# Moving the transposes of x off the tensor engine: SBUF block moves by DMA plus 32×32 vector-engine transposes, with the ordering reworked around them

A Trainium2 kernel in raw Bass, reviewed for correctness before it was run.

## The reference

~~~python
import numpy as np
import jax
import jax.numpy as jnp
def _softmax(x, axis=-1):
    return jax.nn.softmax(x, axis=axis)
def _gelu(x):
    return jax.nn.gelu(x, approximate=True)
def _silu(x):
    return jax.nn.silu(x)
def _sigmoid(x):
    return jax.nn.sigmoid(x)
def _layernorm(x, axis=-1, eps=1e-05):
    m = jnp.mean(x, axis=axis, keepdims=True)
    v = jnp.var(x, axis=axis, keepdims=True)
    return (x - m) / jnp.sqrt(v + eps)
def _scatter_add(tgt, idx, src, axis=0):
    return tgt.at[idx].add(src)
def _segment_sum(src, seg, n):
    return jax.ops.segment_sum(src, seg, n)
kernel_name = 'mk_cond_resid_d1_seqx_r2_372cbf'
def setup_inputs(seed: int=0):
    np.random.seed(seed)
    _w = jnp.asarray
    def _rec_inputs():
        import jax
        import jax.numpy as jnp
        _rk = jax.random.key(seed)
        x = -0.0003929 + 0.9999 * jax.random.normal(jax.random.fold_in(_rk, 1), (128, 128, 512), jnp.float32)
        _lenS = 128 - jax.random.randint(jax.random.fold_in(_rk, 7), (128,), 0, max(1, 128 // 4) + 1, jnp.int32)
        _lenS2 = 128 - jax.random.randint(jax.random.fold_in(_rk, 8), (128,), 0, max(1, 128 // 4) + 1, jnp.int32)
        cond_1024 = 0.00782532 + 1.00527 * jax.random.normal(jax.random.fold_in(_rk, 11), (128, 512), jnp.float32)
        return (x, cond_1024)
    x, cond_1024 = _rec_inputs()
    def _L0_cond_setup():
        import jax, jax.numpy as jnp
        import numpy as np
        EPS = 1e-08
        key = jax.random.key(seed)
        ks = jax.random.split(key, 8)
        B, S, D, H = (8, 1024, 512, 512)
        scale = 1.0 / np.sqrt(D)
        return {'input_seq': jax.random.normal(ks[0], (B, S, D), dtype=jnp.float32), 'initial_hidden': jax.random.normal(ks[1], (B, H), dtype=jnp.float32), 'W_f': jax.random.normal(ks[2], (H, D), dtype=jnp.float32) * scale, 'b_f': jnp.zeros((H,), dtype=jnp.float32), 'W_i': jax.random.normal(ks[3], (H, D), dtype=jnp.float32) * scale, 'b_i': jnp.zeros((H,), dtype=jnp.float32), 'W_h': jax.random.normal(ks[4], (H, D), dtype=jnp.float32) * scale, 'b_h': jnp.zeros((H,), dtype=jnp.float32)}
    _L0_cond_all = _L0_cond_setup()
    _L0_cond_in = {k: v for k, v in _L0_cond_all.items() if k in ('W_f', 'b_f', 'W_i', 'b_i', 'W_h', 'b_h')}
    del _L0_cond_all
    return {'x': x, 'cond_1024': cond_1024, 'L0_cond_W_f': _L0_cond_in['W_f'], 'L0_cond_b_f': _L0_cond_in['b_f'], 'L0_cond_W_i': _L0_cond_in['W_i'], 'L0_cond_b_i': _L0_cond_in['b_i'], 'L0_cond_W_h': _L0_cond_in['W_h'], 'L0_cond_b_h': _L0_cond_in['b_h']}
def reference(x, cond_1024, L0_cond_W_f, L0_cond_b_f, L0_cond_W_i, L0_cond_b_i, L0_cond_W_h, L0_cond_b_h):
    import jax
    import jax.numpy as jnp
    def _L0_cond_ref(input_seq, initial_hidden, W_f, b_f, W_i, b_i, W_h, b_h):
        import jax, jax.numpy as jnp
        import numpy as np
        EPS = 1e-08
        forget_gate = jax.nn.sigmoid(jnp.einsum('bsd,hd->bsh', input_seq, W_f) + b_f)
        input_gate = jax.nn.sigmoid(jnp.einsum('bsd,hd->bsh', input_seq, W_i) + b_i)
        gate_sum = forget_gate + input_gate + EPS
        forget_norm = forget_gate / gate_sum
        input_norm = input_gate / gate_sum
        candidate = jnp.einsum('bsd,hd->bsh', input_seq, W_h) + b_h
        new_info = input_norm * candidate
        log_ret = jnp.log(forget_norm + EPS)
        log_cumprod = jnp.cumsum(log_ret, axis=1)
        B, _, H = log_cumprod.shape
        padded = jnp.concatenate([jnp.zeros((B, 1, H), dtype=log_cumprod.dtype), log_cumprod], axis=1)
        scaling = jnp.exp(log_cumprod[:, -1:, :] - padded[:, :-1, :])
        hidden = jnp.cumsum(scaling * new_info, axis=1)
        hidden = hidden + jnp.exp(log_cumprod) * initial_hidden[:, None, :]
        return hidden
    x = x + _L0_cond_ref(x, cond_1024, L0_cond_W_f, L0_cond_b_f, L0_cond_W_i, L0_cond_b_i, L0_cond_W_h, L0_cond_b_h)
    return x
_drawn_inputs = setup_inputs
def setup_inputs(seed=0):
    import zlib
    import numpy as np
    out = dict(_drawn_inputs(seed))
    spreads = {'L0_cond_b_f': (0.0, 2.0), 'L0_cond_b_i': (0.0, 2.0), 'L0_cond_b_h': (0.0, 2.0)}
    factors = {'L0_cond_W_f': 3.734, 'L0_cond_W_i': 3.713}
    for name, (base, spread) in spreads.items():
        noise = np.random.default_rng([zlib.crc32(name.encode()), seed]).standard_normal(out[name].shape)
        drawn = base * np.exp(spread * noise) if base else spread * noise
        out[name] = jnp.asarray(drawn.astype(out[name].dtype))
    for name, factor in factors.items():
        out[name] = (out[name] * factor).astype(out[name].dtype)
    return out
~~~

## The kernel before

This version passed the check below.

~~~python
from contextlib import ExitStack
import concourse.bass as bass
from concourse import mybir
P = 128
F32 = mybir.dt.float32
F32R = mybir.dt.float32r
ALU = mybir.AluOpType
ACT = mybir.ActivationFunctionType
BATCH, TIME, DIM = 128, 128, 512
HIDDEN = 512
GB = 4
GROUPS = BATCH // GB
TOK = GB * TIME
KC = DIM // P
HC = HIDDEN // P
PAD = TIME + 1
SLOTS = 4
EPS = 1e-8
FORGET, INPUT, CAND = range(3)
assert TIME == P and TOK == 512 and GROUPS % SLOTS == 0 and KC == HC == GB == 4
def build(nc, x, cond, w_f, b_f, w_i, b_i, w_h, b_h, out):
    ctx = ExitStack()
    with ctx:
        def sb(name, shape, dt=F32):
            return ctx.enter_context(nc.sbuf_tensor(name, shape, dt))
        def bank(name):
            return ctx.enter_context(nc.psum_tensor(name, [P, TOK], F32))
        def sem(name):
            return ctx.enter_context(nc.semaphore(name))
        x_tile = [sb(f"x_tile{s}", [P, GB, DIM]) for s in range(SLOTS)]
        xt_high = [sb(f"xt_high{s}", [P, KC, TOK], F32R) for s in range(2)]
        xt_low = [sb(f"xt_low{s}", [P, KC, TOK], F32R) for s in range(2)]
        wt_high = sb("wt_high", [P, 3, KC, HIDDEN], F32R)
        wt_low = sb("wt_low", [P, 3, KC, HIDDEN], F32R)
        forget = sb("forget", [P, HC, TOK])
        inp = sb("inp", [P, HC, TOK])
        norm = sb("norm", [P, HC, TOK])
        info = sb("info", [P, HC, TOK])
        log_ret = sb("log_ret", [P, HC, GB * PAD])
        cum_log = sb("cum_log", [P, HC, GB * PAD])
        decay = sb("decay", [P, HC, TOK])
        scaled = sb("scaled", [P, HC, TOK])
        keep_pad = sb("keep_pad", [P, GB * PAD])
        keep = sb("keep", [P, TOK])
        ident = sb("ident", [P, P])
        eps = sb("eps", [P, 1])
        cond_rows = sb("cond_rows", [BATCH, HIDDEN])
        cond_t = sb("cond_t", [P, HC, BATCH])
        cond_group = sb("cond_group", [P, HC, GB])
        bias_rows = sb("bias_rows", [3 * HC, P])
        bias = sb("bias", [P, 3 * HC])
        last_decay = x_tile[GROUPS % SLOTS]
        w_rows = [forget, inp, norm]
        logit_bank = [[bank(f"logits{s}_{k}") for k in range(3)] for s in range(2)]
        xt_bank = bank("xt_bank")
        ht_bank = bank("ht_bank")
        w_banks = [*logit_bank[1], ht_bank]
        first_banks = [xt_bank, *logit_bank[0]]
        last_banks = [ht_bank, *logit_bank[0]]
        x_loaded = [sem(f"x_loaded{s}") for s in range(SLOTS)]
        stored = [sem(f"stored{s}") for s in range(SLOTS)]
        last_stored = [sem(f"last_stored{b}") for b in range(GB)]
        w_loaded = [sem(f"w_loaded{h}") for h in range(HC)]
        small_loaded = [sem("bias_loaded"), sem("cond_loaded")]
        consts_zeroed = sem("consts_zeroed")
        ident_ready = sem("ident_ready")
        consts_ready = sem("consts_ready")
        small_transposed = sem("small_transposed")
        small_ready = sem("small_ready")
        w_transposed = sem("w_transposed")
        w_high_ready = sem("w_high_ready")
        w_low_ready = sem("w_low_ready")
        xt_ready = sem("xt_ready")
        x_high_ready = sem("x_high_ready")
        x_low_ready = sem("x_low_ready")
        logits_ready = [sem(f"logits_ready{k}") for k in range(3)]
        forget_ready = sem("forget_ready")
        input_ready = sem("input_ready")
        gate_sum_ready = sem("gate_sum_ready")
        cand_gated = sem("cand_gated")
        log_sum_ready = sem("log_sum_ready")
        recip_ready = sem("recip_ready")
        forget_normed = sem("forget_normed")
        info_ready = sem("info_ready")
        log_ret_ready = sem("log_ret_ready")
        cum_log_ready = sem("cum_log_ready")
        scaling_ready = sem("scaling_ready")
        cond_group_ready = sem("cond_group_ready")
        info_scaled = sem("info_scaled")
        info_summed = sem("info_summed")
        hidden_ready = sem("hidden_ready")
        ht_ready = sem("ht_ready")
        out_ready = sem("out_ready")
        def quarters(it, k, more=0):
            return it * (4 * SLOTS) + (4 * k + more)
        def decay_of(last_group):
            return last_decay if last_group else decay
        def seg(t, h):
            return t[:, h, :].rearrange("p (b s) -> p b s", s=PAD)
        block = ctx.enter_context(nc.Block())
        @block.sync
        def _(sp):
            def load(it, k):
                s = k % SLOTS
                first = it * (SLOTS * GB) + k * GB
                sp.dma_start(
                    x_tile[s][:, :, :], x[bass.ds(first, GB), :, :].rearrange("b s d -> s b d")
                ).then_inc(x_loaded[s], 16)
            def store(it, k):
                s = k % SLOTS
                first = it * (SLOTS * GB) + k * GB
                sp.wait_ge(out_ready, quarters(it, k, 4))
                sp.dma_start(
                    out[bass.ds(first, GB), :, :].rearrange("b s d -> s b d"), x_tile[s][:, :, :]
                ).then_inc(stored[s], 16)
            def store_last(it, k):
                for b in range(GB):
                    sp.wait_ge(out_ready, quarters(it, k, b + 1))
                    sp.dma_start(
                        out[GB * (it * SLOTS + k) + b, :, :], x_tile[k % SLOTS][:, b, :]
                    ).then_inc(last_stored[b], 16)
            def period(it, k, more):
                store(it, k - 1)
                if more:
                    sp.wait_ge(stored[(k - 1) % SLOTS], it * 16 + 16 * ((k - 1) // SLOTS + 1))
                    load(it, k + SLOTS - 1)
            def load_weights(h):
                for rows, w in zip(w_rows, (w_f, w_i, w_h)):
                    sp.dma_start(
                        rows[:, h, :], w[h * P : (h + 1) * P, :]
                    ).then_inc(w_loaded[h], 16)
            load_weights(0)
            load(0, 0)
            for k, b in enumerate((b_f, b_i, b_h)):
                sp.dma_start(
                    bias_rows[k * HC : (k + 1) * HC, :], b.rearrange("(c p) -> c p", p=P)
                ).then_inc(small_loaded[0], 16)
            for h in range(1, HC):
                load_weights(h)
            sp.dma_start(cond_rows[:, :], cond).then_inc(small_loaded[1], 16)
            for k in range(1, SLOTS):
                load(0, k)
            with sp.Fori(0, GROUPS // SLOTS - 1) as it:
                for k in range(1, SLOTS + 1):
                    period(it, k, True)
            for k in range(1, SLOTS):
                period(GROUPS // SLOTS - 1, k, False)
            store_last(GROUPS // SLOTS - 1, SLOTS - 1)
            for s in range(SLOTS):
                sp.wait_ge(stored[s], 16 * (GROUPS // SLOTS - (s == SLOTS - 1)))
            for b in range(GB):
                sp.wait_ge(last_stored[b], 16)
        @block.gpsimd
        def _(pool):
            nc.gpsimd.memset(ident[:, :], 0.0).then_inc(consts_zeroed, 1)
            pool.wait_ge(consts_zeroed, 1)
            nc.gpsimd.affine_select(
                out=ident[:, :], in_=ident[:, :], compare_op=ALU.not_equal, fill=1.0,
                base=0, pattern=[[-1, P]], channel_multiplier=1,
            ).then_inc(ident_ready, 1)
            def sum_gates(it, k, h, first=False):
                pool.wait_ge(input_ready, quarters(it, k, h + 1))
                if not first:
                    pool.wait_ge(info_ready, quarters(it, k, h - 3))
                nc.gpsimd.tensor_tensor(
                    norm[:, h, :], forget[:, h, :], inp[:, h, :], ALU.add
                ).then_inc(gate_sum_ready, 1)
            def take_cond(it, k, first=False):
                if first:
                    pool.wait_ge(small_ready, 2)
                else:
                    pool.wait_ge(hidden_ready, quarters(it, k))
                nc.gpsimd.tensor_copy(
                    cond_group[:, :, :], cond_t[:, :, bass.ds(it * (SLOTS * GB) + k * GB, GB)]
                ).then_inc(cond_group_ready, 1)
            def period(it, k, first=False):
                sum_gates(it, k, 0, first)
                sum_gates(it, k, 1, first)
                take_cond(it, k, first)
                sum_gates(it, k, 2, first)
                sum_gates(it, k, 3, first)
            period(0, 0, first=True)
            with pool.Fori(0, GROUPS // SLOTS - 1) as it:
                for k in range(1, SLOTS + 1):
                    period(it, k)
            for k in range(1, SLOTS):
                period(GROUPS // SLOTS - 1, k)
        @block.scalar
        def _(act):
            def split_high(it, k, c, source=xt_bank):
                act.wait_ge(xt_ready, quarters(it, k, c + 1))
                nc.scalar.copy(xt_high[k % 2][:, c, :], source[:, :]).then_inc(x_high_ready, 1)
            def recurrence(it, k, split, chunks=range(HC), last_group=False):
                decay = decay_of(last_group)
                nc.scalar.preload_act_table_set("natural_log_exp_and_others")
                for h in chunks:
                    act.wait_ge(gate_sum_ready, quarters(it, k, h + 1))
                    nc.scalar.activation(
                        norm[:, h, :], norm[:, h, :], ACT.Ln, bias=eps[:, 0:1]
                    ).then_inc(log_sum_ready, 1)
                for h in chunks:
                    act.wait_ge(log_sum_ready, quarters(it, k, h + 1))
                    nc.scalar.activation(
                        norm[:, h, :], norm[:, h, :], ACT.Exp, scale=-1.0
                    ).then_inc(recip_ready, 1)
                if split:
                    split_high(it, k + 2, 0)
                for h in chunks:
                    act.wait_ge(forget_normed, quarters(it, k, h + 1))
                    nc.scalar.activation(
                        seg(log_ret, h)[:, :, 1:PAD],
                        forget[:, h, :].rearrange("p (b s) -> p b s", s=TIME),
                        ACT.Ln, bias=eps[:, 0:1],
                    ).then_inc(log_ret_ready, 1)
                if last_group:
                    act.wait_ge(hidden_ready, quarters(it, k))
                    act.wait_ge(stored[GROUPS % SLOTS], 16 * (GROUPS // SLOTS))
                else:
                    act.wait_ge(ht_ready, quarters(it, k))
                for h in chunks:
                    act.wait_ge(cum_log_ready, quarters(it, k, h + 1))
                    cum = seg(cum_log, h)
                    nc.scalar.activation(
                        decay[:, h, :].rearrange("p (b s) -> p b s", s=TIME), cum[:, :, 1:PAD], ACT.Exp
                    )
                    for b in range(GB):
                        last = nc.scalar.activation(
                            scaled[:, h, b * TIME : (b + 1) * TIME], cum[:, b, 0:TIME],
                            ACT.Exp, bias=cum[:, b, TIME:PAD], scale=-1.0,
                        )
                    last.then_inc(scaling_ready, 1)
                    if split and h == 1:
                        split_high(it, k + 2, 1)
            def gates(it, k, split, chunks=range(HC)):
                nc.scalar.preload_act_table_set("sigmoid_and_others")
                for h in chunks:
                    for kind, gate, ready in ((FORGET, forget, forget_ready), (INPUT, inp, input_ready)):
                        act.wait_ge(logits_ready[kind], quarters(it, k, h + 1))
                        nc.scalar.activation(
                            gate[:, h, :], logit_bank[h % 2][kind][:, :], ACT.Sigmoid,
                            bias=bias[:, kind * HC + h : kind * HC + h + 1],
                        ).then_inc(ready, 1)
                    if split and h in (1, 2):
                        split_high(it, k + 1, h + 1)
            def weights_high(h):
                for kind in range(3):
                    n = 3 * h + kind
                    act.wait_ge(w_transposed, n + 1)
                    nc.scalar.copy(
                        wt_high[:, kind, :, h * P : (h + 1) * P],
                        w_banks[n % len(w_banks)][:, :].rearrange("p (c u) -> p c u", u=P),
                    ).then_inc(w_high_ready, 1)
            weights_high(0)
            for c in range(KC):
                split_high(0, 0, c, first_banks[c])
            weights_high(1)
            act.wait_ge(small_transposed, 1)
            nc.scalar.copy(bias[:, :], logit_bank[0][CAND][:, 0 : 3 * HC]).then_inc(small_ready, 1)
            weights_high(2)
            weights_high(3)
            act.wait_ge(small_transposed, 2)
            nc.scalar.copy(cond_t[:, :, :], xt_bank[:, :]).then_inc(small_ready, 1)
            for c in range(2):
                split_high(0, 1, c)
            act.wait_ge(small_ready, 1)
            act.wait_ge(consts_ready, 4)
            act.wait_ge(w_transposed, 3 * HC)
            gates(0, 0, True)
            with act.Fori(0, GROUPS // SLOTS - 1) as it:
                for k in range(1, SLOTS + 1):
                    recurrence(it, k - 1, True)
                    gates(it, k, True)
            last_it = GROUPS // SLOTS - 1
            for k in range(1, SLOTS - 1):
                recurrence(last_it, k - 1, True)
                gates(last_it, k, True)
            recurrence(last_it, SLOTS - 2, False)
            for chunks in ((0, 1), (2, 3)):
                gates(last_it, SLOTS - 1, False, chunks)
                recurrence(last_it, SLOTS - 1, False, chunks, last_group=True)
        @block.vector
        def _(dve):
            def split_low(it, k, c, source=xt_bank):
                dve.wait_ge(x_high_ready, quarters(it, k, c + 1))
                nc.vector.tensor_tensor(
                    xt_low[k % 2][:, c, :], source[:, :], xt_high[k % 2][:, c, :].bitcast(F32),
                    ALU.subtract,
                ).then_inc(x_low_ready, 1)
            def gate_candidate(it, k, h):
                dve.wait_ge(input_ready, quarters(it, k, h + 1))
                dve.wait_ge(logits_ready[CAND], quarters(it, k, h + 1))
                nc.vector.scalar_tensor_tensor(
                    info[:, h, :], logit_bank[h % 2][CAND][:, :],
                    bias[:, CAND * HC + h : CAND * HC + h + 1], inp[:, h, :], ALU.add, ALU.mult,
                ).then_inc(cand_gated, 1)
            def norm_forget(it, k, h):
                dve.wait_ge(recip_ready, quarters(it, k, h + 1))
                nc.vector.tensor_tensor(
                    forget[:, h, :], forget[:, h, :], norm[:, h, :], ALU.mult
                ).then_inc(forget_normed, 1)
            def norm_info(it, k, h):
                dve.wait_ge(cand_gated, quarters(it, k, h + 1))
                nc.vector.tensor_tensor(
                    info[:, h, :], info[:, h, :], norm[:, h, :], ALU.mult
                ).then_inc(info_ready, 1)
            def sum_logs(it, k, h):
                dve.wait_ge(log_ret_ready, quarters(it, k, h + 1))
                nc.vector.tensor_tensor_scan(
                    cum_log[:, h, :], keep_pad[:, :], log_ret[:, h, :], 0.0, ALU.mult, ALU.add
                ).then_inc(cum_log_ready, 1)
            def scale_info(it, k, h):
                dve.wait_ge(scaling_ready, quarters(it, k, h + 1))
                dve.wait_ge(info_ready, quarters(it, k, h + 1))
                nc.vector.tensor_tensor(
                    info[:, h, :], info[:, h, :], scaled[:, h, :], ALU.mult
                ).then_inc(info_scaled, 1)
            def sum_info(it, k, h):
                dve.wait_ge(info_scaled, quarters(it, k, h + 1))
                nc.vector.tensor_tensor_scan(
                    scaled[:, h, :], keep[:, :], info[:, h, :], 0.0, ALU.mult, ALU.add
                ).then_inc(info_summed, 1)
            def add_initial(it, k, h, last_group=False):
                decay = decay_of(last_group)
                dve.wait_ge(info_summed, quarters(it, k, h + 1))
                for b in range(GB):
                    t = slice(b * TIME, (b + 1) * TIME)
                    last = nc.vector.scalar_tensor_tensor(
                        decay[:, h, t], decay[:, h, t], cond_group[:, h, b : b + 1],
                        scaled[:, h, t], ALU.mult, ALU.add,
                    )
                last.then_inc(hidden_ready, 1)
            def add_x(it, k, b, source=ht_bank):
                dve.wait_ge(ht_ready, quarters(it, k, b + 1))
                nc.vector.tensor_tensor(
                    x_tile[k % SLOTS][:, b, :], source[:, :], x_tile[k % SLOTS][:, b, :], ALU.add
                ).then_inc(out_ready, 1)
            def period(it, k, split=True, last=False):
                for h in range(HC):
                    norm_forget(it, k - 1, h)
                if split:
                    split_low(it, k + 1, 0)
                for h in range(HC):
                    norm_info(it, k - 1, h)
                    sum_logs(it, k - 1, h)
                dve.wait_ge(cond_group_ready, it * SLOTS + k)
                scale_info(it, k - 1, 0)
                scale_info(it, k - 1, 1)
                if split:
                    split_low(it, k + 1, 1)
                sum_info(it, k - 1, 0)
                sum_info(it, k - 1, 1)
                add_initial(it, k - 1, 0)
                scale_info(it, k - 1, 2)
                add_initial(it, k - 1, 1)
                sum_info(it, k - 1, 2)
                scale_info(it, k - 1, 3)
                gate_candidate(it, k, 0)
                sum_info(it, k - 1, 3)
                add_initial(it, k - 1, 2)
                add_initial(it, k - 1, 3)
                gate_candidate(it, k, 1)
                if last:
                    half_recurrence(it, k, 0, (0, 1, 2, 3))
                    half_recurrence(it, k, 2, ())
                    return
                if split:
                    split_low(it, k + 1, 2)
                gate_candidate(it, k, 2)
                if split:
                    split_low(it, k + 1, 3)
                add_x(it, k - 1, 0)
                add_x(it, k - 1, 1)
                add_x(it, k - 1, 2)
                gate_candidate(it, k, 3)
                add_x(it, k - 1, 3)
            def half_recurrence(it, k, h, added):
                added = iter(added)
                def add_next():
                    for b in added:
                        add_x(it, k - 1, b)
                        return
                norm_forget(it, k, h)
                norm_forget(it, k, h + 1)
                for n in (h, h + 1):
                    if h:
                        gate_candidate(it, k, n)
                    sum_logs(it, k, n)
                for n in (h, h + 1):
                    norm_info(it, k, n)
                    add_next()
                dve.wait_ge(cond_group_ready, it * SLOTS + (k + 1))
                for n in (h, h + 1):
                    scale_info(it, k, n)
                    sum_info(it, k, n)
                    add_initial(it, k, n, last_group=True)
                    add_next()
            nc.vector.memset(keep_pad[:, :], 1.0).then_inc(consts_ready, 1)
            nc.vector.memset(keep[:, :], 1.0).then_inc(consts_ready, 1)
            nc.vector.memset(eps[:, :], EPS).then_inc(consts_ready, 1)
            nc.vector.memset(
                log_ret[:, :, :].rearrange("p h (b s) -> p (h b) s", s=PAD)[:, :, 0:1], 0.0
            ).then_inc(consts_ready, 1)
            dve.wait_ge(consts_ready, 2)
            nc.vector.memset(
                keep_pad[:, :].rearrange("p (b s) -> p b s", s=PAD)[:, :, 0:1], 0.0
            ).then_inc(consts_ready, 1)
            nc.vector.memset(
                keep[:, :].rearrange("p (b s) -> p b s", s=TIME)[:, :, 0:1], 0.0
            ).then_inc(consts_ready, 1)
            def weights_low(h):
                for kind in range(3):
                    n = 3 * h + kind
                    dve.wait_ge(w_high_ready, n + 1)
                    w = (slice(None), kind, slice(None), slice(h * P, (h + 1) * P))
                    nc.vector.tensor_tensor(
                        wt_low[w], w_banks[n % len(w_banks)][:, :].rearrange("p (c u) -> p c u", u=P),
                        wt_high[w].bitcast(F32), ALU.subtract,
                    ).then_inc(w_low_ready, 1)
            weights_low(0)
            for c in range(KC):
                split_low(0, 0, c, first_banks[c])
            for h in range(1, HC):
                weights_low(h)
            for c in range(2):
                split_low(0, 1, c)
            dve.wait_ge(consts_ready, 6)
            dve.wait_ge(small_ready, 1)
            gate_candidate(0, 0, 0)
            gate_candidate(0, 0, 1)
            split_low(0, 1, 2)
            gate_candidate(0, 0, 2)
            split_low(0, 1, 3)
            gate_candidate(0, 0, 3)
            with dve.Fori(0, GROUPS // SLOTS - 1) as it:
                for k in range(1, SLOTS + 1):
                    period(it, k)
            last_it = GROUPS // SLOTS - 1
            period(last_it, 1)
            period(last_it, 2)
            period(last_it, 3, split=False, last=True)
            for b in range(GB):
                add_x(last_it, SLOTS - 1, b, last_banks[b])
        @block.tensor
        def _(pe):
            def transpose_x(it, k, c, into=xt_bank):
                if c == 0:
                    pe.wait_ge(x_loaded[k % SLOTS], it * 16 + 16 * (k // SLOTS + 1))
                if k:
                    pe.wait_ge(x_low_ready, quarters(it, k, c))
                for b in range(GB):
                    last = nc.tensor.transpose(
                        into[:, b * TIME : (b + 1) * TIME],
                        x_tile[k % SLOTS][:, b, c * P : (c + 1) * P], ident[:, :],
                    )
                last.then_inc(xt_ready, 1)
            def transpose_hidden(it, k, b):
                if b == 0:
                    pe.wait_ge(hidden_ready, quarters(it, k, HC))
                if b:
                    pe.wait_ge(out_ready, quarters(it, k, b))
                for h in range(HC):
                    last = nc.tensor.transpose(
                        ht_bank[:, h * P : (h + 1) * P],
                        decay[:, h, b * TIME : (b + 1) * TIME], ident[:, :],
                    )
                last.then_inc(ht_ready, 1)
            def project(it, k, h, kind, first=False, part=(0, 1, 2, 3)):
                if h == 0 and kind == FORGET:
                    pe.wait_ge(x_low_ready, quarters(it, k, KC))
                if first and h == 0:
                    pe.wait_ge(w_low_ready, kind + 1)
                if first and h == 1:
                    pe.wait_ge(w_low_ready, 3 * HC)
                if part[0] == 0 and (not first or h >= 2):
                    freed = (forget_ready, input_ready, cand_gated)[kind]
                    pe.wait_ge(freed, quarters(it, k, h - 1))
                high, low = xt_high[k % 2], xt_low[k % 2]
                units = slice(h * P, (h + 1) * P)
                for c in part:
                    for n, (w, xt) in enumerate(((wt_high, high), (wt_high, low), (wt_low, high))):
                        last = nc.tensor.matmul(
                            logit_bank[h % 2][kind][:, :], w[:, kind, c, units], xt[:, c, :],
                            start=c == 0 and n == 0, stop=c == KC - 1 and n == 2,
                        )
                if part[-1] == KC - 1:
                    last.then_inc(logits_ready[kind], 1)
            def period(it, k, split=True):
                for h in range(HC):
                    project(it, k, h, FORGET)
                    if split and h != 1:
                        transpose_x(it, k + 1, h)
                    if h == 3:
                        transpose_hidden(it, k - 1, 0)
                    project(it, k, h, INPUT)
                    if h == 3:
                        transpose_hidden(it, k - 1, 1)
                        project(it, k, h, CAND, part=(0, 1))
                        transpose_hidden(it, k - 1, 2)
                        project(it, k, h, CAND, part=(2, 3))
                        transpose_hidden(it, k - 1, 3)
                    else:
                        project(it, k, h, CAND)
                    if split and h == 0:
                        transpose_x(it, k + 1, 1)
            def transpose_weights(h):
                pe.wait_ge(w_loaded[h], 48)
                for kind in range(3):
                    n = 3 * h + kind
                    if n >= len(w_banks):
                        pe.wait_ge(w_low_ready, n - len(w_banks) + 1)
                    for c in range(KC):
                        last = nc.tensor.transpose(
                            w_banks[n % len(w_banks)][:, c * P : (c + 1) * P],
                            w_rows[kind][:, h, c * P : (c + 1) * P], ident[:, :],
                        )
                    last.then_inc(w_transposed, 1)
            pe.wait_ge(ident_ready, 1)
            transpose_weights(0)
            for c in range(KC):
                transpose_x(0, 0, c, first_banks[c])
            transpose_weights(1)
            pe.wait_ge(x_low_ready, KC)
            pe.wait_ge(small_loaded[0], 48)
            nc.tensor.transpose(
                logit_bank[0][CAND][:, 0 : 3 * HC], bias_rows[:, :], ident[0 : 3 * HC, 0 : 3 * HC]
            ).then_inc(small_transposed, 1)
            project(0, 0, 0, FORGET, first=True)
            transpose_weights(2)
            project(0, 0, 0, INPUT, first=True)
            transpose_weights(3)
            pe.wait_ge(small_loaded[1], 16)
            for h in range(HC):
                last = nc.tensor.transpose(
                    xt_bank[:, h * BATCH : (h + 1) * BATCH],
                    cond_rows[:, h * P : (h + 1) * P], ident[:, :],
                )
            last.then_inc(small_transposed, 1)
            pe.wait_ge(small_ready, 1)
            project(0, 0, 0, CAND, first=True)
            pe.wait_ge(small_ready, 2)
            transpose_x(0, 1, 0)
            for h in range(1, HC):
                project(0, 0, h, FORGET, first=True)
                transpose_x(0, 1, h)
                project(0, 0, h, INPUT, first=True)
                project(0, 0, h, CAND, first=True)
            with pe.Fori(0, GROUPS // SLOTS - 1) as it:
                for k in range(1, SLOTS + 1):
                    period(it, k)
            last_it = GROUPS // SLOTS - 1
            period(last_it, 1)
            period(last_it, 2)
            k = SLOTS - 1
            for h in range(2):
                for kind in (FORGET, INPUT, CAND):
                    project(last_it, k, h, kind)
            for h in range(2, HC):
                project(last_it, k, h, FORGET)
                transpose_hidden(last_it, k - 1, 2 * h - 4)
                project(last_it, k, h, INPUT)
                transpose_hidden(last_it, k - 1, 2 * h - 3)
            for h in range(2, HC):
                project(last_it, k, h, CAND)
            pe.wait_ge(cand_gated, quarters(last_it, k, HC))
            pe.wait_ge(out_ready, quarters(last_it, k))
            for h in range(HC):
                if h >= HC - 2:
                    pe.wait_ge(hidden_ready, quarters(last_it, k, h + 1))
                elif h == 0:
                    pe.wait_ge(hidden_ready, quarters(last_it, k, HC - 2))
                for b in range(GB):
                    last = nc.tensor.transpose(
                        last_banks[b][:, h * P : (h + 1) * P],
                        last_decay[:, h, b * TIME : (b + 1) * TIME], ident[:, :],
                    )
                    if h == HC - 1:
                        last.then_inc(ht_ready, 1)
_INS = ["x", "cond_1024", "L0_cond_W_f", "L0_cond_b_f", "L0_cond_W_i", "L0_cond_b_i", "L0_cond_W_h", "L0_cond_b_h"]
def kernel(**inputs):
    import numpy as _np
    import concourse.bacc as _bacc
    from concourse import mybir as _mybir
    from concourse.bass_utils import run_bass_kernel_spmd as _run
    nc = _bacc.Bacc("TRN2", target_bir_lowering=False, num_devices=1)
    arrays, args = {}, []
    for name in _INS:
        a = _np.ascontiguousarray(inputs[name])
        arrays[f"in_{name}_dram"] = a
        args.append(nc.dram_tensor(f"in_{name}_dram", a.shape, _mybir.dt.from_np(a.dtype), kind="ExternalInput").ap())
    args.append(nc.dram_tensor("out_0_dram", (BATCH, TIME, DIM), F32, kind="ExternalOutput").ap())
    build(nc, *args)
    r = _run(nc, [arrays], core_ids=[0])
    return r.results[0]["out_0_dram"]
~~~

## The change

The change takes the per-group transposes of `x` away from TensorE, so that after group 0 it runs only projections and hidden-state transposes. `move_blocks` uses 16 SBUF-to-SBUF DMAs per group to place 32×32 blocks in double-buffered `x_blocks`. One VectorE transpose per 128-feature chunk then yields the full transpose in `xt_bank`. The high/low splits, the candidate gating and the prologue's cond transpose are moved to fit, and new waits replace orderings that TensorE program order used to give.

~~~diff
--- before.py
+++ after.py
@@ -12,8 +12,9 @@
 GROUPS = BATCH // GB
 TOK = GB * TIME
 KC = DIM // P
 HC = HIDDEN // P
+SQ = 32
 PAD = TIME + 1
 SLOTS = 4
 EPS = 1e-8
 FORGET, INPUT, CAND = range(3)
@@ -27,8 +28,9 @@
             return ctx.enter_context(nc.psum_tensor(name, [P, TOK], F32))
         def sem(name):
             return ctx.enter_context(nc.semaphore(name))
         x_tile = [sb(f"x_tile{s}", [P, GB, DIM]) for s in range(SLOTS)]
+        x_blocks = [sb(f"x_blocks{s}", [P, GB * KC, TIME]) for s in range(2)]
         xt_high = [sb(f"xt_high{s}", [P, KC, TOK], F32R) for s in range(2)]
         xt_low = [sb(f"xt_low{s}", [P, KC, TOK], F32R) for s in range(2)]
         wt_high = sb("wt_high", [P, 3, KC, HIDDEN], F32R)
         wt_low = sb("wt_low", [P, 3, KC, HIDDEN], F32R)
@@ -59,8 +61,9 @@
         last_banks = [ht_bank, *logit_bank[0]]
         x_loaded = [sem(f"x_loaded{s}") for s in range(SLOTS)]
         stored = [sem(f"stored{s}") for s in range(SLOTS)]
         last_stored = [sem(f"last_stored{b}") for b in range(GB)]
+        blocks_loaded = [sem(f"blocks_loaded{s}") for s in range(2)]
         w_loaded = [sem(f"w_loaded{h}") for h in range(HC)]
         small_loaded = [sem("bias_loaded"), sem("cond_loaded")]
         consts_zeroed = sem("consts_zeroed")
         ident_ready = sem("ident_ready")
@@ -105,8 +108,18 @@
                 first = it * (SLOTS * GB) + k * GB
                 sp.dma_start(
                     x_tile[s][:, :, :], x[bass.ds(first, GB), :, :].rearrange("b s d -> s b d")
                 ).then_inc(x_loaded[s], 16)
+            def move_blocks(it, k):
+                rows = x_tile[k % SLOTS][:, :, :].rearrange("s b (c a d) -> s (b c) a d", c=KC, d=SQ)
+                blocks = x_blocks[k % 2]
+                sp.wait_ge(x_loaded[k % SLOTS], it * 16 + 16 * (k // SLOTS + 1))
+                for a in range(P // SQ):
+                    for t in range(TIME // SQ):
+                        sp.dma_start(
+                            blocks[a * SQ : (a + 1) * SQ, :, t * SQ : (t + 1) * SQ],
+                            rows[t * SQ : (t + 1) * SQ, :, a, :],
+                        ).then_inc(blocks_loaded[k % 2], 16)
             def store(it, k):
                 s = k % SLOTS
                 first = it * (SLOTS * GB) + k * GB
                 sp.wait_ge(out_ready, quarters(it, k, 4))
@@ -119,8 +132,10 @@
                     sp.dma_start(
                         out[GB * (it * SLOTS + k) + b, :, :], x_tile[k % SLOTS][:, b, :]
                     ).then_inc(last_stored[b], 16)
             def period(it, k, more):
+                if more or k < SLOTS - 2:
+                    move_blocks(it, k + 2)
                 store(it, k - 1)
                 if more:
                     sp.wait_ge(stored[(k - 1) % SLOTS], it * 16 + 16 * ((k - 1) // SLOTS + 1))
                     load(it, k + SLOTS - 1)
@@ -139,8 +154,11 @@
                 load_weights(h)
             sp.dma_start(cond_rows[:, :], cond).then_inc(small_loaded[1], 16)
             for k in range(1, SLOTS):
                 load(0, k)
+            move_blocks(0, 1)
+            move_blocks(0, 2)
+            sp.wait_ge(xt_ready, 2 * KC)
             with sp.Fori(0, GROUPS // SLOTS - 1) as it:
                 for k in range(1, SLOTS + 1):
                     period(it, k, True)
             for k in range(1, SLOTS):
@@ -187,8 +205,10 @@
                 period(GROUPS // SLOTS - 1, k)
         @block.scalar
         def _(act):
             def split_high(it, k, c, source=xt_bank):
+                if c == 0 and k >= 2:
+                    act.wait_ge(logits_ready[CAND], quarters(it, k - 1))
                 act.wait_ge(xt_ready, quarters(it, k, c + 1))
                 nc.scalar.copy(xt_high[k % 2][:, c, :], source[:, :]).then_inc(x_high_ready, 1)
             def recurrence(it, k, split, chunks=range(HC), last_group=False):
                 decay = decay_of(last_group)
@@ -239,10 +259,12 @@
                         nc.scalar.activation(
                             gate[:, h, :], logit_bank[h % 2][kind][:, :], ACT.Sigmoid,
                             bias=bias[:, kind * HC + h : kind * HC + h + 1],
                         ).then_inc(ready, 1)
-                    if split and h in (1, 2):
-                        split_high(it, k + 1, h + 1)
+                        if split and h == 3 and kind == FORGET:
+                            split_high(it, k + 1, 3)
+                    if split and h == 2:
+                        split_high(it, k + 1, 2)
             def weights_high(h):
                 for kind in range(3):
                     n = 3 * h + kind
                     act.wait_ge(w_transposed, n + 1)
@@ -258,9 +280,9 @@
             nc.scalar.copy(bias[:, :], logit_bank[0][CAND][:, 0 : 3 * HC]).then_inc(small_ready, 1)
             weights_high(2)
             weights_high(3)
             act.wait_ge(small_transposed, 2)
-            nc.scalar.copy(cond_t[:, :, :], xt_bank[:, :]).then_inc(small_ready, 1)
+            nc.scalar.copy(cond_t[:, :, :], logit_bank[0][CAND][:, :]).then_inc(small_ready, 1)
             for c in range(2):
                 split_high(0, 1, c)
             act.wait_ge(small_ready, 1)
             act.wait_ge(consts_ready, 4)
@@ -279,14 +301,27 @@
                 gates(last_it, SLOTS - 1, False, chunks)
                 recurrence(last_it, SLOTS - 1, False, chunks, last_group=True)
         @block.vector
         def _(dve):
-            def split_low(it, k, c, source=xt_bank):
+            def transpose_x(it, k, c):
+                if c == 0:
+                    n = 16 * (P // SQ) * (TIME // SQ)
+                    dve.wait_ge(blocks_loaded[k % 2], it * (2 * n) + n * ((k + 1) // 2))
+                nc.vector.transpose(
+                    xt_bank[:, :].rearrange("p (b s) -> p b s", s=TIME),
+                    x_blocks[k % 2][:, :, :].rearrange("p (b c) s -> p b c s", c=KC)[:, :, c, :],
+                ).then_inc(xt_ready, 1)
+            def split_low(it, k, c, source=xt_bank, after=True):
                 dve.wait_ge(x_high_ready, quarters(it, k, c + 1))
                 nc.vector.tensor_tensor(
                     xt_low[k % 2][:, c, :], source[:, :], xt_high[k % 2][:, c, :].bitcast(F32),
                     ALU.subtract,
                 ).then_inc(x_low_ready, 1)
+                if after:
+                    if c < KC - 1:
+                        transpose_x(it, k, c + 1)
+                    else:
+                        transpose_x(it, k + 1, 0)
             def gate_candidate(it, k, h):
                 dve.wait_ge(input_ready, quarters(it, k, h + 1))
                 dve.wait_ge(logits_ready[CAND], quarters(it, k, h + 1))
                 nc.vector.scalar_tensor_tensor(
@@ -333,9 +368,9 @@
                 dve.wait_ge(ht_ready, quarters(it, k, b + 1))
                 nc.vector.tensor_tensor(
                     x_tile[k % SLOTS][:, b, :], source[:, :], x_tile[k % SLOTS][:, b, :], ALU.add
                 ).then_inc(out_ready, 1)
-            def period(it, k, split=True, last=False):
+            def period(it, k, split=True, last=False, more=True):
                 for h in range(HC):
                     norm_forget(it, k - 1, h)
                 if split:
                     split_low(it, k + 1, 0)
@@ -344,32 +379,30 @@
                     sum_logs(it, k - 1, h)
                 dve.wait_ge(cond_group_ready, it * SLOTS + k)
                 scale_info(it, k - 1, 0)
                 scale_info(it, k - 1, 1)
-                if split:
-                    split_low(it, k + 1, 1)
                 sum_info(it, k - 1, 0)
                 sum_info(it, k - 1, 1)
                 add_initial(it, k - 1, 0)
                 scale_info(it, k - 1, 2)
                 add_initial(it, k - 1, 1)
+                gate_candidate(it, k, 0)
                 sum_info(it, k - 1, 2)
                 scale_info(it, k - 1, 3)
-                gate_candidate(it, k, 0)
                 sum_info(it, k - 1, 3)
                 add_initial(it, k - 1, 2)
                 add_initial(it, k - 1, 3)
+                if split:
+                    split_low(it, k + 1, 1)
                 gate_candidate(it, k, 1)
                 if last:
                     half_recurrence(it, k, 0, (0, 1, 2, 3))
                     half_recurrence(it, k, 2, ())
                     return
-                if split:
-                    split_low(it, k + 1, 2)
                 gate_candidate(it, k, 2)
-                if split:
-                    split_low(it, k + 1, 3)
+                split_low(it, k + 1, 2)
                 add_x(it, k - 1, 0)
+                split_low(it, k + 1, 3, after=more)
                 add_x(it, k - 1, 1)
                 add_x(it, k - 1, 2)
                 gate_candidate(it, k, 3)
                 add_x(it, k - 1, 3)
@@ -417,9 +450,9 @@
                         wt_high[w].bitcast(F32), ALU.subtract,
                     ).then_inc(w_low_ready, 1)
             weights_low(0)
             for c in range(KC):
-                split_low(0, 0, c, first_banks[c])
+                split_low(0, 0, c, first_banks[c], after=c == KC - 1)
             for h in range(1, HC):
                 weights_low(h)
             for c in range(2):
                 split_low(0, 1, c)
@@ -435,23 +468,19 @@
                 for k in range(1, SLOTS + 1):
                     period(it, k)
             last_it = GROUPS // SLOTS - 1
             period(last_it, 1)
-            period(last_it, 2)
+            period(last_it, 2, more=False)
             period(last_it, 3, split=False, last=True)
             for b in range(GB):
                 add_x(last_it, SLOTS - 1, b, last_banks[b])
         @block.tensor
         def _(pe):
-            def transpose_x(it, k, c, into=xt_bank):
-                if c == 0:
-                    pe.wait_ge(x_loaded[k % SLOTS], it * 16 + 16 * (k // SLOTS + 1))
-                if k:
-                    pe.wait_ge(x_low_ready, quarters(it, k, c))
+            def transpose_first_x(c):
                 for b in range(GB):
                     last = nc.tensor.transpose(
-                        into[:, b * TIME : (b + 1) * TIME],
-                        x_tile[k % SLOTS][:, b, c * P : (c + 1) * P], ident[:, :],
+                        first_banks[c][:, b * TIME : (b + 1) * TIME],
+                        x_tile[0][:, b, c * P : (c + 1) * P], ident[:, :],
                     )
                 last.then_inc(xt_ready, 1)
             def transpose_hidden(it, k, b):
                 if b == 0:
@@ -483,13 +512,11 @@
                             start=c == 0 and n == 0, stop=c == KC - 1 and n == 2,
                         )
                 if part[-1] == KC - 1:
                     last.then_inc(logits_ready[kind], 1)
-            def period(it, k, split=True):
+            def period(it, k):
                 for h in range(HC):
                     project(it, k, h, FORGET)
-                    if split and h != 1:
-                        transpose_x(it, k + 1, h)
                     if h == 3:
                         transpose_hidden(it, k - 1, 0)
                     project(it, k, h, INPUT)
                     if h == 3:
@@ -499,10 +526,8 @@
                         project(it, k, h, CAND, part=(2, 3))
                         transpose_hidden(it, k - 1, 3)
                     else:
                         project(it, k, h, CAND)
-                    if split and h == 0:
-                        transpose_x(it, k + 1, 1)
             def transpose_weights(h):
                 pe.wait_ge(w_loaded[h], 48)
                 for kind in range(3):
                     n = 3 * h + kind
@@ -515,10 +540,11 @@
                         )
                     last.then_inc(w_transposed, 1)
             pe.wait_ge(ident_ready, 1)
             transpose_weights(0)
+            pe.wait_ge(x_loaded[0], 16)
             for c in range(KC):
-                transpose_x(0, 0, c, first_banks[c])
+                transpose_first_x(c)
             transpose_weights(1)
             pe.wait_ge(x_low_ready, KC)
             pe.wait_ge(small_loaded[0], 48)
             nc.tensor.transpose(
@@ -528,21 +554,19 @@
             transpose_weights(2)
             project(0, 0, 0, INPUT, first=True)
             transpose_weights(3)
             pe.wait_ge(small_loaded[1], 16)
+            pe.wait_ge(small_ready, 1)
             for h in range(HC):
                 last = nc.tensor.transpose(
-                    xt_bank[:, h * BATCH : (h + 1) * BATCH],
+                    logit_bank[0][CAND][:, h * BATCH : (h + 1) * BATCH],
                     cond_rows[:, h * P : (h + 1) * P], ident[:, :],
                 )
             last.then_inc(small_transposed, 1)
-            pe.wait_ge(small_ready, 1)
+            pe.wait_ge(small_ready, 2)
             project(0, 0, 0, CAND, first=True)
-            pe.wait_ge(small_ready, 2)
-            transpose_x(0, 1, 0)
             for h in range(1, HC):
                 project(0, 0, h, FORGET, first=True)
-                transpose_x(0, 1, h)
                 project(0, 0, h, INPUT, first=True)
                 project(0, 0, h, CAND, first=True)
             with pe.Fori(0, GROUPS // SLOTS - 1) as it:
                 for k in range(1, SLOTS + 1):
~~~

## The check

The check is the build for the chip, then a run in the instruction-level simulator with its race detector on. The run must end, and the outputs must be finite and agree with the reference within bounds. The ways it can end:

A. it passes
B. a data race: two accesses to the same memory (SBUF, PSUM or DRAM) that nothing orders, a PSUM bank conflict among them
C. a semaphore race: a wait that different increments can meet, or an increment or clear that is not ordered with a wait and can change what the wait sees
D. deadlock or hang: instructions wait on each other for ever, whether the build finds the cycle, the simulator stops, or the run times out
E. NaN or inf turns up in an output or on the way
F. wrong values: finite, but they differ from the reference by more than the check allows
G. a read of memory that was never written or still holds another tile's data, or an access out of bounds
H. the build refuses the kernel: no space, an operand or instruction that the hardware rules do not allow, or a check of the builder such as low-precision accumulation
I. the chip stops the program with an error

## The review, before the run

**Layout.** `move_blocks` puts `x[t*32+i, b, c, a, j]` at partition `a*32+i`, column `t*32+j`. VectorE transposes each 32×32 block independently (the Trainium skill, "VectorE: DVE Perf Modes"). The result at partition `a*32+j`, column `t*32+i` is x transposed for chunk c, which is what `project` expects. All operands are fp32, and a 4-byte VectorE write into PSUM is allowed.

**Space.** SBUF was about 185.3 KiB per partition. `x_blocks` adds 16 KiB, giving about 201.3 KiB against about 208 KiB usable (the Trainium skill, "SBUF — State Buffer"). The PSUM banks are unchanged at eight.

**`blocks_loaded`.** One move adds 16×16 = 256. The wait is `it*(2*n) + n*((k+1)//2)`. For k=1..6 at it=0 it gives 256, 256, 512, 512, 768, 768. Slot 1 holds groups 1, 3, 5 and slot 0 holds groups 2, 4, 6, so each value is exact. Moves cover groups 1 and 2 (prologue), 3 to 30 (loop) and 31 (tail, `k < SLOTS - 2`).

**`x_blocks` reuse.** `move_blocks(it, k + 2)` overwrites the slot read by group k's transposes. SP has already waited in `store(it, k - 2)` for all four `add_x(k-2)`. In VectorE order, `add_x(k-2, 3)` follows `split_low(k, 3)`, which needs transpose (k,3) through ScalarE. The first loop trip has no earlier store, and `sp.wait_ge(xt_ready, 2 * KC)` covers it. Two moves on one semaphore are therefore never in flight together.

**`x_tile`.** The move waits on `x_loaded`, and that load was issued one period earlier. `add_x` of the same group comes after the `blocks_loaded` wait. Reload still waits on `stored`.

**`xt_high` and `xt_low` reuse.** Previously the x transpose ran on TensorE after CAND(k-2). That ordering is gone. `act.wait_ge(logits_ready[CAND], quarters(it, k - 1))` replaces it: the count 4(k-1) means every CAND through group k-2. `split_low` inherits the ordering through `x_high_ready`.

**`xt_bank`.** VectorE writes, ScalarE reads after `xt_ready`, VectorE reads after `x_high_ready`, then VectorE overwrites. ScalarE and VectorE never touch the bank at the same time. `xt_ready` now has two incrementers. TensorE's four all precede VectorE's fifth, because `split_low(0,0,3)` waits for `x_high_ready` 4.

**Least trusted place.** `transpose_x` directly follows `split_low` on VectorE and overwrites `xt_bank` without waiting on `x_low_ready`. This is write-after-read in one strict FIFO. The measured same-engine hazard is read-after-write, and the read-back here goes through ScalarE and two semaphores. The old kernel offers no unsynchronised pair of this kind to compare with, so a stricter detector could object.

**Deadlock, steady state.**
- `gate_candidate(k,0)` now precedes `sum_info(k-1,2)`. It needs ScalarE to finish recurrence(k-1), which needs `cum_log_ready` and transpose (k+1,1), both earlier on VectorE.
- `split_high(k+1,2)` needs transpose (k+1,2), which precedes `gate_candidate(k,1)`.
- `split_high(k+1,3)` follows FORGET(k,3) and needs transpose (k+1,3), behind `gate_candidate(k,2)`, whose inputs are ready.
- `add_x(k-1,0)` needs only F(k,3) and the hidden transpose.
- Transpose (k+2,0) needs a move that SP issues before it blocks in `store(k-1)`.

**Prologue and tail.** Cond now goes through `logit_bank[0][CAND]`, after `small_ready` 1 frees it from bias. CAND(0,0,0) waits for `small_ready` 2 and starts a fresh accumulation. In the tail, `more=False` stops a transpose of group 32, and the `last` period returns before the unconditional `split_low`.

**`info`.** `gate_candidate(k,0)` still follows `add_initial(k-1,0)`, which waited for `info_summed`.

**Numerics.** The transpose only moves data, and the split and projection arithmetic is unchanged.

Chances: A 70%, B 11%, C 2%, D 4%, E 1%, F 4%, G 1%, H 6%, I 1%.

Forecast: A

## The result

The version failed with a data race.

~~~text
RaceCondition: Single-core race (core 0)
WRITE(xt_bank) without proper synchronization with prior op READ(xt_bank) which is DVE instruction #10, but this WRITE is only synchronized with DVE instructions through #2.
Prior Instruction I-1184 : DVE TensorTensor wait:S[x_high_ready]>=1 out=[dt.float32r@xt_low0_set:[[2048, 128], [1, 512]]] in=[dt.float32@xt_bank_set:[[512, 128], [1, 512]], dt.float32@xt_high0_set:[[2048, 128], [1, 512]]] op=AluOpType.subtract  update:S[x_low_ready]++1
Current Instruction I-1192 : DVE StreamTranspose wait:S[blocks_loaded1]>=256 out=[dt.float32@xt_bank_set:[[512, 128], [1, 512]]] in=[dt.float32@x_blocks1_set:[[2048, 128], [512, 4], [1, 128]]]  update:S[xt_ready]++1
~~~

## The repair

A later version passed the same check. Against the failing version:

~~~diff
--- before.py
+++ after.py
@@ -153,9 +153,10 @@
             for h in range(1, HC):
                 load_weights(h)
             sp.dma_start(cond_rows[:, :], cond).then_inc(small_loaded[1], 16)
-            for k in range(1, SLOTS):
+            load(0, 1)
+            move_blocks(0, 1)
+            for k in range(2, SLOTS):
                 load(0, k)
-            move_blocks(0, 1)
             move_blocks(0, 2)
             sp.wait_ge(xt_ready, 2 * KC)
             with sp.Fori(0, GROUPS // SLOTS - 1) as it:
@@ -306,6 +307,7 @@
                 if c == 0:
                     n = 16 * (P // SQ) * (TIME // SQ)
                     dve.wait_ge(blocks_loaded[k % 2], it * (2 * n) + n * ((k + 1) // 2))
+                dve.wait_ge(x_low_ready, quarters(it, k, c))
                 nc.vector.transpose(
                     xt_bank[:, :].rearrange("p (b s) -> p b s", s=TIME),
                     x_blocks[k % 2][:, :, :].rearrange("p (b c) s -> p b c s", c=KC)[:, :, c, :],
@@ -451,9 +453,10 @@
                     ).then_inc(w_low_ready, 1)
             weights_low(0)
             for c in range(KC):
-                split_low(0, 0, c, first_banks[c], after=c == KC - 1)
+                split_low(0, 0, c, first_banks[c], after=False)
             for h in range(1, HC):
                 weights_low(h)
+            transpose_x(0, 1, 0)
             for c in range(2):
                 split_low(0, 1, c)
             dve.wait_ge(consts_ready, 6)
~~~

## Which parts matter

Each of these was run through the same check:

- only the part of the repair at lines 156 to 158 (from `for k in range(1, SLOTS):`) of the failing version: failed with a data race, as before
- only the part of the repair at lines 309 to 309 (from `nc.vector.transpose(`) of the failing version: passed the check
- only the part of the repair at lines 454 to 457 (from `split_low(0, 0, c, first_banks[c], after=c == KC - 1)`) of the failing version: failed with a data race, as before

## Why

**The fault.** Both instructions in the message run on VectorE and touch `xt_bank`. The reader is `split_low`, whose subtract takes `source[:, :]`. The writer is the new `transpose_x`, called through `if after:` at the end of a `split_low`. Nothing makes the writer wait until the reader has completed. `transpose_x` waits only on `blocks_loaded`, and only when `c == 0`.

Before the change the transposes ran on TensorE behind `pe.wait_ge(x_low_ready, quarters(it, k, c))`. The change deletes that wait along with the TensorE function and puts nothing in its place on VectorE.

**Counting to the message.**
- The six `memset` instructions are VectorE #1 to #6, and `weights_low(0)` issues #7 to #9.
- `split_low(0, 0, 0, first_banks[0])` is then #10. `first_banks[0]` is `xt_bank`, and its wait is `x_high_ready` at 1. This matches the prior instruction.
- The calls for c = 1, 2, 3 are #11 to #13 and read the other first banks.
- The last of them has `after=c == KC - 1` true, so it calls `transpose_x(0, 1, 0)`. Its wait is 256 on `blocks_loaded[1]`, which matches the current instruction.

Up to there, the only wait that covers earlier VectorE work is `dve.wait_ge(consts_ready, 2)`, hence "through #2". The other waits do not help:
- `w_high_ready` and `x_high_ready` come from ScalarE, which at this point depends only on TensorE transposes.
- Those transposes wait on `ident_ready`, `w_loaded[0]` and `x_loaded[0]`, so no VectorE completion is behind them.
- `blocks_loaded` comes from SP, which waited on `x_loaded`.

Program order on VectorE does not satisfy the detector for this pair.

The same pair recurs wherever `split_low` calls `transpose_x(it, k, c + 1)` or `transpose_x(it, k + 1, 0)`. The tool stopped at the first.

**The repair.** The added line is `dve.wait_ge(x_low_ready, quarters(it, k, c))` inside `transpose_x`. `split_low(k, c)` raises `x_low_ready` to `quarters(it, k, c + 1)` when it completes. The next transpose, of chunk c + 1, waits for exactly that number. Across groups, `transpose_x(it, k + 1, 0)` waits for `quarters(it, k + 1, 0)`, the count after all four splits of group k. For the reported pair the wait is 4, reached when #13 completes.

Every later write to `xt_bank` goes through `transpose_x`, so one line covers them all. The wait cannot block itself, because the splits it counts stand earlier on VectorE. Run alone, this part passed. It adds a real completion order and does not merely hide the pair.

**The other parts.** Putting `move_blocks(0, 1)` ahead of the loads of slots 2 and 3 changes only the order and timing of SP's DMAs; it adds no order between the two VectorE instructions. Alone it failed with a data race, as before.

Moving `transpose_x(0, 1, 0)` behind the `weights_low` loop also failed alone. In that position the first pair is ordered indirectly:
- TensorE runs `pe.wait_ge(x_low_ready, KC)` before `transpose_weights(2)`.
- ScalarE's copies of those weights follow it, and `weights_low(2)` waits for the copies.

But `split_low(0, 1, 0)` is still followed by an unguarded `transpose_x(0, 1, 1)`. That this is the pair reported in that run is an inference, because its message is not printed. Neither part is needed for the check. Whether they save time is not run.

**Not settled.** The runs do not show whether the bytes ever came out wrong, since the race stopped the check before any comparison of values.

## On a chip

Harm on a chip is not shown. The Trainium skill's page "VectorE: DVE Perf Modes" measures stale data for a read after an unsynchronised write on the same engine and says an instruction that is not held may start before the earlier one has drained, but it measures no case of a write overtaking an earlier read. Both accesses come from one engine, so the PSUM collision rule between different engines does not apply either.

## The review in hindsight

The review named the right two functions and called this the least trusted place: "overwrites `xt_bank` without waiting on `x_low_ready`". It gave B 11% and forecast A.

The step that went wrong is what the forecast drew from "This is write-after-read in one strict FIFO." The description is right, but it was taken to mean that issue order is enough for the race detector, and no line of code was offered for that.

The next step compounds it: "The old kernel offers no unsynchronised pair of this kind to compare with". That was treated as an open question, but it counts against the change. If the passing kernel has no such bare pair, no evidence says a bare one is accepted.

The code offered two signs before any run. The diff removes `pe.wait_ge(x_low_ready, quarters(it, k, c))` and no VectorE wait replaces it. The kernel also waits on its own engine elsewhere: `dve.wait_ge(consts_ready, 2)` stands between two VectorE writes.

The review's own `info` paragraph leaned on `info_summed`. There `gate_candidate` overwrites what the VectorE instruction in `sum_info` read. That is the same kind of pair, kept behind a semaphore.

The rest of its tracing agrees with the run in which the single wait was enough to pass.

## What to carry to other kernels

When work moves from one engine to another, list every wait that stood in front of it and show what replaces each one, including waits that now look redundant because producer and consumer share an engine. This check did not accept VectorE program order for a write after a read, so look for a wait, on the overwriting instruction or earlier on its engine, that cannot be met before the reader has completed. Put that wait in the one function that does the overwriting: here that single line passed, while moving the first call elsewhere still failed.
